# A change to a kernel

A Trainium2 kernel in raw Bass. Each change is traced through the code before it is run; then its result is given, and at the end why.

## The inputs

From the reference program:

~~~python
kernel_name = 'mk_rec_standalone_d1_rec_r8_705aee'
_drawn_inputs = setup_inputs
def setup_inputs(seed: int=0):
    np.random.seed(seed)
    _w = jnp.asarray
    def _rec_inputs():
        import jax
        import jax.numpy as jnp
        _rk = jax.random.key(seed)
        r_input = jax.random.randint(jax.random.fold_in(_rk, 1), (512, 200), 23, 149997, jnp.int32)
        return r_input
    r_input = _rec_inputs()
    def _L0_rec_setup():
        import jax, jax.numpy as jnp
        import numpy as np
        NTOKEN = 18750
        NINP = 64
        NHID = 2 * NINP
        NEDGE = 300000
        B, L = (64, 200)
        def gcn_conv(x, W, b, src, dst, n):
            h = x @ W
            deg = jnp.zeros((n,), h.dtype).at[dst].add(1.0) + 1.0
            dinv = jax.lax.rsqrt(deg)
            norm = dinv[src] * dinv[dst]
            agg = jax.ops.segment_sum(h[src] * norm[:, None], dst, num_segments=n)
            return agg + h * (dinv * dinv)[:, None] + b
        key = jax.random.key(seed)
        ks = jax.random.split(key, 8)
        def xavier(k, shape):
            scale = (2.0 / (shape[0] + shape[1])) ** 0.5
            return scale * jax.random.normal(k, shape, jnp.float32)
        emb = xavier(ks[0], (NTOKEN, NINP)).at[0].set(0.0)
        W1 = xavier(ks[1], (NINP, NHID))
        b1 = jnp.zeros((NHID,), jnp.float32)
        W2 = xavier(ks[2], (NHID, NINP))
        b2 = jnp.zeros((NINP,), jnp.float32)
        edge_index = jax.random.randint(ks[3], (2, NEDGE), 0, NTOKEN, dtype=jnp.int32).astype(jnp.int64)
        inp = jax.random.randint(ks[4], (B, L), 0, NTOKEN, dtype=jnp.int32).astype(jnp.int64)
        input_timestamp = jax.random.randint(ks[5], (B, L), 0, 37500, dtype=jnp.int32).astype(jnp.int64)
        return {'emb': emb, 'W1': W1, 'b1': b1, 'W2': W2, 'b2': b2, 'input': inp, 'input_timestamp': input_timestamp, 'edge_index': edge_index}
    _L0_rec_all = _L0_rec_setup()
    _L0_rec_in = {k: v for k, v in _L0_rec_all.items() if k in ('emb', 'W1', 'b1', 'W2', 'b2', 'input_timestamp', 'edge_index')}
    del _L0_rec_all
    return {'r_input': r_input, 'L0_rec_emb': _L0_rec_in['emb'], 'L0_rec_W1': _L0_rec_in['W1'], 'L0_rec_b1': _L0_rec_in['b1'], 'L0_rec_W2': _L0_rec_in['W2'], 'L0_rec_b2': _L0_rec_in['b2'], 'L0_rec_input_timestamp': _L0_rec_in['input_timestamp'], 'L0_rec_edge_index': _L0_rec_in['edge_index']}
def setup_inputs(seed=0):
    import zlib
    import numpy as np
    out = dict(_drawn_inputs(seed))
    spreads = {'L0_rec_b1': (0.0, 0.1), 'L0_rec_b2': (0.0, 0.1)}
    factors = {'L0_rec_emb': 8.0, 'L0_rec_W1': 8.0}
    for name, (base, spread) in spreads.items():
        noise = np.random.default_rng([zlib.crc32(name.encode()), seed]).standard_normal(out[name].shape)
        drawn = base * np.exp(spread * noise) if base else spread * noise
        out[name] = jnp.asarray(drawn.astype(out[name].dtype))
    for name, factor in factors.items():
        out[name] = (out[name] * factor).astype(out[name].dtype)
    return out
~~~

## The kernel

This version passes the check below. Parts that the changes do not touch are left out, as marked.

~~~python
import struct
from contextlib import ExitStack
import concourse.bass as bass
from concourse import mybir
ALU = mybir.AluOpType
ACT = mybir.ActivationFunctionType
AX = mybir.AxisListType
F32 = mybir.dt.float32
BF16 = mybir.dt.bfloat16
I32 = mybir.dt.int32
I16 = mybir.dt.int16
P = 128
NODES, F, HID, EDGES = 18750, 64, 128, 300000
# ... lines 14 to 23 left out
BLOCKS = -(-NODES // P)
BB = 8
NBATCH = 19
PADB = BB * NBATCH
FULLB = NODES // P
TAIL = NODES - FULLB * P
PARTS = 3
ROW = PARTS * F
ARENA = 260 * ROW
# ... lines 33 to 50 left out
SUP, SPE, WIN = 2, 74, 4
CELLS = 37
ST = SPE * CELLS
# ... lines 54 to 57 left out
PER_CELL = WIN * PER_Q
HALF_U = OU // 2
OT = 2 * SPE
BT = 8
HB = BT // 2
NB = -(-ST // BT)
GT = -(-ST // P)
# ... lines 65 to 68 left out
UR = 8
# ... lines 70 to 72 left out
PT = 2 * BT
# ... lines 74 to 82 left out
ROWTOP = SPE * SUP * P + 255
SLOT = SUP * P
NROWS = BLOCKS * P
# ... lines 86 to 90 left out
def groups_with(column):
    for groups in range(1, SPE):
# ... lines 93 to 95 left out
    return SPE
GROUPS = [groups_with(BOUNDS[q + 1] - 1) for q in range(EG)]
REACH = [min(groups * SLOT, NROWS) for groups in GROUPS]
# ... lines 99 to 101 left out
assert BOUNDS[-1] == USED and BOUNDS[EG] == EARLY_COLS
def gcn_program(nc, r_input, emb, w1, b1, w2, b2, edges, out):
    table = nc.dram_tensor("table", (PADB * P, ROW), BF16, kind="Internal").ap()
# ... lines 105 to 107 left out
    table1 = nc.dram_tensor("table1", (BLOCKS * P, ROW), BF16, kind="Internal").ap()
# ... lines 109 to 111 left out
    with ctx:
        def sb(name, shape, dt):
            return ctx.enter_context(nc.sbuf_tensor(name, shape, dt))
        def sem(name):
            return ctx.enter_context(nc.semaphore(name))
        arena = sb("arena", [P, ARENA], BF16)
        xtab = arena[:, 0:PADB * ROW]
        xtab4 = xtab.rearrange("p (b a f) -> p b a f", a=PARTS, f=F)
        acc = arena[:, PADB * ROW:PADB * ROW + 2 * PADB * F].bitcast(F32)
        acc3 = acc.rearrange("p (b f) -> p b f", f=F)
        raw = xtab.bitcast(I32)
# ... lines 123 to 126 left out
        temp = arena[:, PADB * ROW + 2 * FREE_FROM * F:PADB * ROW + 2 * FULLB * F].bitcast(F32)
# ... lines 128 to 134 left out
        o_rows = flags_at[:, 0:CELLS * PER_CELL]
# ... lines 136 to 139 left out
        qrow = own_at[:, GT * PER_CELL:GT * PER_CELL + 2 * WIN * QROW].rearrange("p (n e) -> p n e", n=2)
        tail = arena[:, PADB * ROW + 2 * PADB * F:ARENA].bitcast(F32)
# ... lines 142 to 159 left out
        oh = sb("oh", [P, max(5 * BLOCKS * HH, DEEP * BT * SUP * P)], BF16)
        grow_t = sb("grow_t", [P, max(4 * P * HH, DEEP * BT * ROW)], BF16)
        steps_oh = [grow_t[:, n * P * HH:(n + 1) * P * HH] for n in range(4)]
        block_oh = [oh[:, n * BLOCKS * HH:(n + 1) * BLOCKS * HH] for n in range(5)]
# ... lines 164 to 167 left out
        more_blocks = raw[:, MORE_AT:MORE_AT + 3 * BLOCKS * HH // 2].bitcast(BF16)
        block_oh += [more_blocks[:, n * BLOCKS * HH:(n + 1) * BLOCKS * HH] for n in range(3)]
        grow = grow_t[:, 0:DEEP * BT * ROW].rearrange("p (s e) -> p s e", s=DEEP)
        dwin = oh[:, 0:DEEP * BT * SUP * P].rearrange("p (s h e t) -> p s h e t", s=DEEP, h=HB, t=TT)
        zring = sb("zring", [P, RING, ROW], BF16)
# ... lines 173 to 188 left out
        ends = sb("ends", [P, GT, WIN], I32)
# ... lines 190 to 195 left out
        begin = sb("begin", [P, GT, WIN], I32)
        within = sb("within", [P, WIN], F32)
# ... lines 198 to 206 left out
        xpart = half[:, 0:UR * SUP * ROW // 2].bitcast(BF16).rearrange("p (n k a f) -> p n k a f", n=UR, k=SUP, a=PARTS)
        xres = res[:, :, :].rearrange("p n f -> p (n f)")[:, 0:UR * SUP * F].rearrange("p (n f) -> p n f", n=UR)
# ... lines 209 to 220 left out
        zero = sb("zero", [P, BLOCKS], BF16)
# ... lines 222 to 251 left out
        py = psum[2:4]
        by_steps, by_lanes = psum[7][:, 0:BLOCKS], psum[7][:, 256:256 + BLOCKS]
# ... lines 254 to 309 left out
        gmm = sem("gmm")
        evac = sem("evac")
# ... lines 312 to 322 left out
        x_tr = sem("x_tr")
        x_ends = sem("x_ends")
        x_oh = sem("x_oh")
        x_mm = sem("x_mm")
        x_chain = sem("x_chain")
        held = sem("held")
        setup_mm = sem("setup_mm")
        w_turned = sem("w_turned")
        w_made = sem("w_made")
        node_tr = sem("node_tr")
        node_zt = sem("node_zt")
        node_mm = sem("node_mm")
        node_x = sem("node_x")
        node_h = sem("node_h")
        rest_mm = sem("rest_mm")
        unit_sum = sem("unit_sum")
        unit_x = sem("unit_x")
        unit_hi = sem("unit_hi")
        unit_res = sem("unit_res")
# ... lines 342 to 348 stand in the diff
        picked = sem("picked")
        deal_ready = sem("deal_ready")
        deal_out = sem("deal_out")
        deal_in = sem("deal_in")
        last_in = sem("last_in")
        fill_ready = sem("fill_ready")
        filled = sem("filled")
        out_idx = sem("out_idx")
        round_done = sem("round_done")
# ... lines 358 to 364 stand in the diff
        CUT = 3 * COLS
        def cut_last():
            what, stride, src, dst, before, wide, cut = steps[-1]
            assert what == "exchange" and stride < COLS
            steps[-1] = (what, stride, src, dst, before, wide, CUT)
            return done + (0 if cut else 2)
        for k in range(1, SB + 1):
            if k == 7:
                steps.append(("sign", k - 1, cur, other, done, ALL, 0))
                done, cur, other = done + 1, other, cur
            for bit in range(k - 1, -1, -1):
                if k < 7:
                    steps.append(("two ways", (1 << bit, 1 << (k - 1 - bit)), cur, other, done, ALL, 0))
                    done, cur, other = done + 4, other, cur
                    continue
                fresh = k >= 8 and bit in (k - 1, 6)
                if fresh:
                    done = cut_last()
                    turns.append((done, cur, CHUNKS))
# ... lines 384 to 418 left out
        for i, what in enumerate(steps):
# ... lines 420 to 422 left out
        TURN_STEP = [i for i, what in enumerate(steps) if what[0] in ("from_l", "from_t", "units")]
# ... lines 424 to 426 left out
        assert TURN_STEP[LAST_TURN + 1] > DEG_AT + 6
# ... lines 428 to 432 left out
        def open_batch(sl):
            return CELLS * sl // BT
        def close_batch(sl):
            return (CELLS * (sl + 1) - 1) // BT
# ... lines 437 to 446 left out
        assert prep_at(EARLY) - 3 > RANKED
# ... lines 448 to 461 left out
        LATE = [sl for sl in range(SPE) if close_batch(sl) - 2 < LISTED]
        FETCHES = [(max(prep_at(g) - 4, 0), "rank", g, 0) for g in range(2, GT)]
        FETCHES += [(max(prep_at(g) - 1, 0), "cell", g, 0) for g in range(1, GT)]
        FETCHES += [(prep_at(g) + 2, "quarter", g, q) for g in range(1, GT) for q in range(1, WIN)]
        FETCHES += [(ROUND_AT + LIST_STEP * (u // 8) - 1, "unit", u, 0) for u in range(OU)]
        FETCHES.sort(key=lambda fetch: fetch[0])
        def planned(layer):
            due = {}
            for sl in range(SPE):
                if layer or sl not in LATE:
                    for part in range(2):
                        due.setdefault(close_batch(sl) - 2 + part, []).append(("o", sl, part))
            late = {}
            if layer == 0:
                for sl in LATE:
                    at = LISTED + 4 + LATE_STEP * LATE.index(sl)
                    late[at] = sl
                    due[at] = due.get(at, []) + [("m", sl, part) for part in range(2)]
            items = [due.get(j, []) for j in range(NB)]
            assert sum(len(now) for now in items) == OT
            return items, late
        PLAN, MINI = zip(*(planned(layer) for layer in range(2)))
        ITEMS = [[item for now in plan for item in now] for plan in PLAN]
        FIRST_ITEM = [[sum(len(now) for now in plan[:j]) for j in range(NB + 1)] for plan in PLAN]
        NI = len(ITEMS[0])
        def first_block(sl):
            return (sl - 1) % SPE * SUP
        def group_of(b):
            return (b // SUP + 1) % SPE
        def units_of(layer):
            late = {sl: at for at, sl in MINI[layer].items()}
            units = [(first_block(sl), min(SUP, BLOCKS - first_block(sl)), late[sl] + 3 if sl in late else close_batch(sl) + 2)
                     for sl in range(SPE)]
            return sorted(((b, n, min(at, NB)) for b, n, at in units), key=lambda unit: unit[2])
        UNITS = [units_of(layer) for layer in range(2)]
        NU = len(UNITS[0])
        LAG = 9
        assert all(b[2] - a[2] > LAG + 1 or b[2] == NB for a, b in zip(UNITS[0], UNITS[0][UR:]))
# ... lines 500 to 506 stand in the diff
            return 16 * (TAB1[n] + sum(len(stores(b, blocks)) for b, blocks, _ in UNITS[1][n:upto:UR]))
        def units_for(q):
            own = [u for u, (b, n, at) in enumerate(UNITS[1]) if b * P < REACH[q]]
            return max(own) + 1
        UPTO = [units_for(q) for q in range(EG)]
        STORED_AT = [UNITS[1][upto - 1][2] + 10 for upto in UPTO]
        FILL_FROM, FILL_STEP, FILLS = 20, 3, RT // FILL
        SCATTER_AT = FILL_FROM + FILL_STEP * FILLS
        TAKEN_AT = [[j for j in range(NB) for _ in PLAN[layer][j]] for layer in range(2)]
        def issued(layer):
            gathers = [(HB * STORED_AT[SET_OF[t]], t) for t in range(EARLY_COLS)] if layer else []
            scatters, fetches = [], [] if layer else list(FETCHES)
            out, i = [], 0
            for slot in range(HB * NB):
                at = slot * STEP[layer]
                half = int(at)
                if at > HB * NB - AHEAD:
                    break
                if i < NI and at >= HB * (TAKEN_AT[layer][i] - LEAD):
                    out.append((half, "rows", i, 0))
                    i += 1
                elif fetches and at >= HB * fetches[0][0]:
                    out.append((half,) + fetches.pop(0)[1:])
                elif gathers and at >= gathers[0][0]:
                    t = gathers.pop(0)[1]
                    out.append((half, "gather", t, 0))
                    if t + 1 in BOUNDS:
                        scatters += [(max(HB * SCATTER_AT, at + 10 * HB), n) for n in COLS_OF[SET_OF[t]]]
                elif scatters and at >= scatters[0][0]:
                    out.append((half, "scatter", scatters.pop(0)[1], 0))
                elif layer and i < NI and (i < RING or HB * (TAKEN_AT[layer][i - RING] + 2) <= at):
                    out.append((half, "rows", i, 0))
                    i += 1
            assert i == NI and not fetches
# ... lines 541 to 545 left out
        def units_at(layer, j):
            return [(u, b, n) for u, (b, n, at) in enumerate(UNITS[layer]) if at == j]
# ... lines 548 to 560 left out
        def bank_plan(layer):
# ... lines 562 to 574 left out
            for j in range(NB):
                for guest in guests_at(layer, j):
                    guest_at[guest] = take(j, guest, j + 4)
                for x in range(HB * j + AHEAD, HB * (j + 1) + AHEAD):
                    if x < HB * NB:
# ... lines 580 to 594 left out
        def _(sp):
# ... lines 596 to 612 left out
            for g in range(NBATCH):
                sp.wait_ge(lo_done, g + 1)
                sp.dma_start(table[g * BB * P:(g + 1) * BB * P, :].rearrange("(b p) f -> p b f", p=P),
                             xtab[:, g * BB * ROW:(g + 1) * BB * ROW].rearrange("p (b f) -> p b f", f=ROW)).then_inc(tab_out, 16)
# ... lines 617 to 627 left out
            def deal_load(lo):
                sp.wait_ge(deal_out, 32)
                n = min(WRAP, DONE8 - lo)
                sp.dma_start(deal[:, lo:lo + n],
                             bass.AP(tensor=dealt.tensor, offset=lo, ap=[[DONE8, P], [DONE8 + 1, n], [1, 1]]),
# ... lines 633 to 636 left out
            def list_load():
                sp.wait_ge(over_out, 16)
                sp.dma_start(o_rows[0:SPE, :], over[0:ST, :].rearrange("(d w) e -> d (w e)", w=CELLS)).then_inc(o_in, 16)
            def unit_out(layer, u, b, n):
                if layer == 0:
                    sp.wait_ge(unit_lo, u + 1)
                    sp.dma_start(table1[b * P:(b + n) * P, :].rearrange("(b p) f -> p b f", p=P),
                                 xpart[:, u % UR, 0:n, :, :].rearrange("p b a f -> p b (a f)")).then_inc(tab1_out[u % UR], 16)
                else:
                    sp.wait_ge(unit_x, NU + u + 1)
                    sp.wait_ge(tab1_out[u % UR], rows_out(u, u % UR))
                    for b1, n1, row in stores(b, n):
                        sp.dma_start(nodes[row:row + n1 * P, :].rearrange("(b p) f -> p b f", p=P),
                                     acc3[:, b1:b1 + n1, :]).then_inc(tab1_out[u % UR], 16)
            rows = out.rearrange("a b f -> (a b) f").rearrange("(p r t) f -> p r (t f)", p=P, t=FILL)
            def fill_part(i):
                if i == 0:
                    sp.wait_ge(tab1_out[LAST_UNIT % UR], rows_out(LAST_UNIT + 1, LAST_UNIT % UR))
                    sp.dma_start(lrow[:, :], nodes[LAST_AT:LAST_AT + 1, :].to_broadcast([P, F])).then_inc(last_in, 16)
                else:
                    sp.wait_ge(fill_ready, 1)
                    sp.dma_start(rows[:, i - 1, :], fill).then_inc(filled, 16)
            def sources_in(layer, p):
                sp.wait_ge(s_ready, layer * NP + max(p - RBUFS + 1, 0) + FREE)
                if layer == 0:
                    sp.wait_ge(rel_out, 16 * (p * PT // P + 1))
# ... lines 663 to 668 stand in the diff
                for p in range(NB):
                    if layer == 0:
                        for name, g in prep_steps(p - 6):
                            if name == "rel":
                                rel_store(g)
                        if p == LIST_AT + 1:
                            list_rows()
                        if p == LIST_AT + 5:
                            list_load()
                        if p == DEAL_AT + 7:
                            deal_store()
                        if p - DEAL_AT - 10 in range(0, 3 * len(DEALS), 3):
                            deal_load(DEALS[(p - DEAL_AT - 10) // 3])
                    for unit in units_at(layer, p - 7 - lag):
                        unit_out(layer, *unit)
                    if p % 2 == 0 and (layer == 0 or p // 2 >= RBUFS):
                        sources_in(layer, p // 2)
# ... lines 686 to 703 stand in the diff
            pool.iota(io_r[:, :], pattern=[[1, RT]], base=0, channel_multiplier=0).then_inc(iotas, 1)
            pool.iota(it_y[:, 0:1], pattern=[[1, 1]], base=0, channel_multiplier=1).then_inc(iotas, 1)
            pool.iota(iorep[:, :, :], pattern=[[1, SUP * P], [0, TT]], base=0, channel_multiplier=0,
                      allow_small_or_imprecise_dtypes=True).then_inc(iotas, 1)
            pool.iota(cell[:, :], pattern=[[P, GT]], base=0, channel_multiplier=1).then_inc(iotas, 1)
            pool.wait_ge(hist_oh, AT_ONCE // 2 + 1)
            pool.iota(sgn_t[:, 6, :], pattern=[[0, P]], base=0, channel_multiplier=0,
                      allow_small_or_imprecise_dtypes=True).then_inc(iotas, 1)
            for k in range(7, SB):
                dst, bits, q = sgn_l[:, k - 7, :], SB - 7, k - 7
                pattern = [[0, 1 << (bits - 2 - q)], [1, 2], [1, 2]] if q < bits - 1 else [[1, 2]]
                if k == 0:
                    pattern[2] = [0, 2]
                if q:
                    pattern = pattern + [[0, 1 << q]]
                pool.iota(dst, pattern=[d for d in pattern if d[1] > 1], base=0, channel_multiplier=0,
                          allow_small_or_imprecise_dtypes=True).then_inc(iotas, 1)
            flat = line.rearrange("t e -> (t e)").rearrange("(n a) -> n a", a=1)
# ... lines 722 to 740 left out
            def unit_keys(u):
                pool.wait_ge(units_ready, u // 8 + 1)
                pool.indirect_dma_start(
                    out=o_keys[0:SPE, u * UNIT:(u + 1) * UNIT], out_offset=None, in_=flat,
                    in_offset=bass.IndirectOffsetOnAxis(ap=o_pos[0:SPE, u:u + 1], axis=0)).then_inc(units_in, 16)
# ... lines 746 to 748 left out
            for q in range(1, WIN):
                quarter_rows(0, q)
            result = out.rearrange("a b f -> (a b) f")
            def early_gather(t):
# ... lines 753 to 755 left out
                if t in BOUNDS:
                    for n in range(UR):
                        pool.wait_ge(tab1_out[n], rows_out(UPTO[SET_OF[t]], n))
# ... lines 759 to 776 left out
            for layer in range(2):
                rows_of = (table, table1)[layer]
                if layer == 0:
                    pool.wait_ge(tab_out, 16 * NBATCH)
                else:
                    for n in range(UR):
                        pool.wait_ge(tab1_out[n], 16 * TAB1[n])
                listed = layer > 0
                for half, what, n, q in ISSUED[layer]:
                    if half:
                        pool.wait_ge(gmm, HB * layer * NB + half)
# ... lines 788 to 799 left out
                    else:
                        if not listed:
                            pool.wait_ge(o_sources, 1)
                            listed = True
                        kind, blk, part = ITEMS[layer][n]
                        col = part * SPE + blk
                        pool.wait_ge(zmm, layer * NI + n + 1)
                        pool.indirect_dma_start(
                            out=zring[:, n % RING, :], out_offset=None, in_=rows_of,
                            in_offset=bass.IndirectOffsetOnAxis(ap=sidx[:, col:col + 1], axis=0)).then_inc(gathered[n % RING], 16)
                if layer:
                    for n in range(UR):
                        pool.wait_ge(tab1_out[n], rows_out(NU, n))
                    for what in (late_gather, scatter):
                        for t in range(EARLY_COLS, USED):
                            what(t)
                    for q in range(QG):
                        pool.wait_ge(put[q], 2 * 16 * len(COLS_OF[q]))
                if layer == 0:
# ... lines 819 to 824 stand in the diff
                        pool.wait_ge(x_idx, t + (layer * ALL + 1))
                        pool.sem_inc(held, 1)
                        pool.indirect_dma_start(
                            out=zring[:, 0, :], out_offset=None, in_=rows_of,
                            in_offset=bass.IndirectOffsetOnAxis(ap=xsrc[:, 0:1], axis=0)).then_inc(x_got[layer], 16)
                    pool.wait_ge(x_sums, layer + 1)
                    if layer == 0:
                        for n in range(UR):
                            pool.wait_ge(tab1_out[n], 16 * TAB1[n])
# ... lines 834 to 840 stand in the diff
                                           acc3[:, b:b + n, :]).then_inc(x_out, 16)
                        pool.wait_ge(x_out, X_ROWS)
                        pool.dma_start(fill.rearrange("p (t f) -> p t f", f=F),
                                       nodes[LAST_AT:LAST_AT + 1, :].unsqueeze(1).to_broadcast([P, FILL, F])).then_inc(x_out, 16)
                        pool.wait_ge(x_out, X_ROWS + 16)
                        pool.dma_start(result.rearrange("(p r t) f -> p r (t f)", p=P, t=FILL),
                                       fill.unsqueeze(1).to_broadcast([P, RT // FILL, FILL * F])).then_inc(x_out, 16)
                        pool.wait_ge(x_out, X_ROWS + 32)
                        pool.sem_inc(round_done, 1)
                        with pool.Fori(0, RCOLS // ROUND) as r:
                            pool.wait_ge(out_idx, r + 1)
                            pool.sem_inc(held, 1)
                            for t in range(ROUND):
                                pool.indirect_dma_start(
                                    out=acc[:, t * F:(t + 1) * F], out_offset=None, in_=nodes,
                                    in_offset=bass.IndirectOffsetOnAxis(ap=oidx[:, 0, t:t + 1], axis=0)).then_inc(gathered[t // OG], 16)
                            for q in range(QG):
                                pool.wait_ge(gathered[q], (r + 1) * (16 * OG) + 16 * ring_used(2, q))
                                pool.sem_inc(held, 1)
# ... lines 860 to 869 left out
                pool.sem_inc(redone, 1)
        @block.scalar
        def _(act):
# ... lines 873 to 883 left out
            def lanes(lo, up):
                for s, n in enumerate(LANES_BY_ACT):
                    if lo <= n < up:
# ... lines 887 to 961 left out
            for layer in range(2):
                for j in range(NB + LAG):
                    if j < NB:
                        act.wait_ge(ymm, layer * NB + j + 1 - DEEP + FREE)
                        for h in range(HB):
                            act.wait_ge(gmm, HB * layer * NB + HB * j + h + 1)
                            act.activation(grow[:, (layer * NB + j) % DEEP, h * 2 * ROW:(h + 1) * 2 * ROW],
                                           psum[HALF_BANK[layer][HB * j + h][0]][:, 0:2 * ROW],
# ... lines 970 to 976 left out
                    if layer == 0:
                        for u, b, n in units_at(0, j - 3):
                            act.wait_ge(unit_x, u + 1)
                            if u >= UR:
                                act.wait_ge(tab1_out[u % UR], 16 * (u // UR))
                            act.activation(xpart[:, u % UR, 0:n, 0, :], acc3[:, b:b + n, :], ACT.Copy).then_inc(unit_hi, 1)
                        for u, b, n in units_at(0, j - 5):
                            act.wait_ge(unit_res, u + 1)
                            act.activation(xpart[:, u % UR, 0:n, 1, :], b3(xres[:, u % UR, 0:n * F]), ACT.Copy).then_inc(unit_mid, 1)
        @block.tensor
        def _(pe):
# ... lines 988 to 1018 left out
            def degrees():
                pe.wait_ge(deg_steps, 1)
                pe.matmul(psum[5][:, 0:BLOCKS], diff[:, :], stepsum[:, 0:BLOCKS], start=True, stop=True).then_inc(setup_mm, 1)
# ... lines 1022 to 1057 left out
            for n, (ready, src, units) in enumerate(turns):
# ... lines 1059 to 1076 left out
                if n == LAST_TURN:
                    assert n + 1 == NBATCH
# ... lines 1079 to 1095 left out
            def bank_free(what, n):
                if what == "half" and n >= 0:
                    pe.wait_ge(evac, HB * layer * NB + n + 1 + FREE)
                if what == "turn":
                    pe.wait_ge(targets_ready, n + 1)
                if what == "mini":
                    pe.wait_ge(mini_out, n + 1)
                if what == "over":
                    pe.wait_ge(o_sources, 1)
                if what == "flag":
                    pe.wait_ge(flag_ready, 1)
            turn_cells(0)
            many = None
            for layer in range(2):
                tab_seen = [0]
                def table_to(blk):
                    while layer and tab_seen[0] < len(PIECES) and blk >= (PIECES[tab_seen[0] - 1][1] if tab_seen[0] else 0):
                        pe.wait_ge(tab_in[tab_seen[0]], 16)
                        tab_seen[0] += 1
                out_of = {}
                for i, item in enumerate(ITEMS[layer]):
                    out_of[item] = i % OHRING
# ... lines 1118 to 1124 stand in the diff
                        mm = pe.matmul(bank[q * ROOM:(q + 1) * ROOM, t % 2 * ROW:(t % 2 + 1) * ROW],
                                       s_oh[:, j // 2 % SBUFS, (j % 2 * BT + t) * P + q * ROOM:(j % 2 * BT + t) * P + (q + 1) * ROOM],
                                       xtab[:, (w * WIN + q) * ROW:(w * WIN + q + 1) * ROW], start=True, stop=True)
                    if t % 2:
                        mm.then_inc(gmm, 1)
                def sums(sl, k):
                    return py[sl % 2][:, k * ROW:(k + 1) * ROW]
                def own_rows(sl):
                    b = first_block(sl)
                    table_to(min(b + SUP, BLOCKS) - 1)
                    pe.matmul(py[sl % 2][:, 0:SUP * ROW], ident_h[:, :], xtab[:, b * ROW:(b + SUP) * ROW], start=True, stop=False)
                def rows_in(item):
                    i = place[item]
                    pe.wait_ge(gathered[i % RING], 16 * (i // RING + 1 + ring_used(layer, i % RING)))
                    return i % RING
                def surplus(j):
                    mini = []
                    for item in PLAN[layer][j]:
                        kind, blk, n = item
# ... lines 1144 to 1151 left out
                    if mini:
                        bank, before = GUEST_BANK[layer][("mini", LATE.index(MINI[layer][j]))]
                        bank_free(*before)
                        pt = psum[bank]
                        ring = [rows_in(item) for item in mini]
                        for k in range(SUP):
                            for n, u in enumerate(ring):
                                mm = pe.matmul(pt[:, k * ROW:(k + 1) * ROW], ooh[:, out_of[mini[n]], k * P:(k + 1) * P], zring[:, u, :],
                                               start=(n == 0), stop=(n == 1))
                                if k == SUP - 1:
                                    mm.then_inc(zmm, 1)
                def scatter(j, t):
                    c = j * BT + t
                    if c >= ST:
                        return
                    sl, w = c // CELLS, c % CELLS
                    if w == 0:
                        own_rows(sl)
                    for k in range(SUP):
                        mm = pe.matmul(sums(sl, k), dwin[:, (layer * NB + j) % DEEP, t // TT, k * P:(k + 1) * P, t % TT],
                                       grow[:, (layer * NB + j) % DEEP, t * ROW:(t + 1) * ROW],
# ... lines 1173 to 1178 stand in the diff
                    if x and x % (2 * HB) == 0:
                        pe.wait_ge(s_ready, layer * NP + FREE + x // (2 * HB) + 1)
                    for t in (x % HB * 2, x % HB * 2 + 1):
                        gather(x // HB, t)
                for x in range(AHEAD):
                    gather_half(x)
                for j in range(NB):
                    pe.wait_ge(d_ready, layer * NB + j + 1)
                    if layer == 0:
                        for name, g in prep_steps(j):
                            if name == "rel":
                                turn_cells(g)
                        if j == OVER_AT:
                            pe.wait_ge(o_ready, 1)
                            pe.wait_ge(targets_ready, GT)
                            bank, before = GUEST_BANK[0][("over", 0)]
                            bank_free(*before)
                            for h in range(2):
                                mm = pe.transpose(psum[bank][:, h * SPE:(h + 1) * SPE], o_keys[0:SPE, h * P:(h + 1) * P], ident[0:SPE, 0:SPE])
# ... lines 1198 to 1205 left out
                    for x in range(HB * j + AHEAD, HB * j + AHEAD + HB):
                        if x < HB * NB:
                            gather_half(x)
                    for h in range(HB):
                        pe.wait_ge(evac, HB * layer * NB + HB * j + h + 1 + FREE)
# ... lines 1211 to 1239 left out
        def _(dve):
# ... lines 1241 to 1256 left out
            def one_hots(n):
                if n >= BLOCK_BUFS:
                    dve.wait_ge(hist_mm, n - BLOCK_BUFS + 1)
                compared(block_oh[n % BLOCK_BUFS], dhi, BLOCKS, n).then_inc(hist_oh, 1)
# ... lines 1261 to 1291 left out
            link(dve.tensor_scalar(group[:, :], group[:, :], float(SPE + 1), None, ALU.min))
            link(dve.scalar_tensor_tensor(out=cell_f[:, :], in0=group[:, :], scalar=-float(CELLS), in1=cc, op0=ALU.mult, op1=ALU.add))
            link(dve.tensor_scalar(bound[:, :], cell_f[:, :], float(WIN), 256.0, ALU.mult, ALU.add))
# ... lines 1295 to 1297 left out
            for q in range(WIN):
# ... lines 1299 to 1319 left out
            link(dve.tensor_scalar(key_b.bitcast(F32), key_a, float(SPE - 1), -float(SPE), ALU.is_equal, ALU.mult))
# ... lines 1321 to 1334 left out
            def deg_step(i):
                if i == 0:
                    dve.wait_ge(counted, 1)
                    link(dve.tensor_copy(stepsum[:, 0:BLOCKS], by_steps))
                    dve.sem_inc(deg_steps, 1)
                    note(dve.tensor_scalar(deg[:, 0:BLOCKS], by_lanes, 1.0, None, ALU.add))
                    link(dve.tensor_scalar(minus_h, ident[:, :], -1.0, None, ALU.mult))
                if i == 2:
                    dve.wait_ge(setup_mm, 4)
                    link(dve.scalar_tensor_tensor(out=deg[:, 0:BLOCKS], in0=psum[5][:, 0:BLOCKS], scalar=0.5, in1=deg[:, 0:BLOCKS],
# ... lines 1345 to 1347 left out
                if i == 4:
# ... lines 1349 to 1354 left out
                    note(dve.memset(dinv[:, BLOCKS:PADB], 0.0))
                    link(dve.tensor_scalar(dinv[:, FULLB:BLOCKS], rowf[:, :], float(TAIL), dinv[:, FULLB:BLOCKS], ALU.is_lt, ALU.mult))
# ... lines 1357 to 1385 left out
            def exchange(src, dst, stride, lo, up):
                a, b = (x[:, lo:up].rearrange("p (g t s) -> p g t s", t=2, s=stride) for x in (src, dst))
# ... lines 1388 to 1390 left out
            for i, (what, k, src, dst, before, wide, cut) in enumerate(steps):
# ... lines 1392 to 1408 left out
                elif what == "exchange":
                    for lo, up in ((0, cut), (cut, wide)) if cut else ((0, wide),):
                        if came:
                            came(lo // COLS, up // COLS)
                        exchange(src, dst, k, lo, up)
# ... lines 1414 to 1439 left out
            assert n_turn == LAST_TURN + EARLY_ROUNDS
# ... lines 1441 to 1468 left out
            def quarters(g):
                dve.wait_ge(cell_in[g % 2], 16 * (g // 2 + 1))
                for q in range(WIN - 1):
                    link(dve.tensor_scalar(beyond[:, 0:SEEN], qrow[:, g % 2, 0:SEEN], ends_f[:, WIN * g + q:WIN * g + q + 1], 0.0,
                                           ALU.is_lt, ALU.add, accum_out=within[:, q:q + 1]))
                note(dve.tensor_scalar(bad[:, g:g + 1], qrow[:, g % 2, SEEN - 1:SEEN], ends_f[:, WIN * g + WIN - 2:WIN * g + WIN - 1], None,
                                       ALU.is_lt))
                link(dve.tensor_tensor(begin[:, g, 1:WIN], within[:, 0:WIN - 1], begin[:, g, 0:1].to_broadcast([P, WIN - 1]), ALU.add))
                dve.sem_inc(quarter_ready, 1)
            def sources(g):
                rows = qrow[:, g % 2, :].rearrange("p (q e) -> p q e", e=QROW)
                end = ends_f[:, WIN * g:WIN * (g + 1)].unsqueeze(2)
                src4, after4 = (x.rearrange("p (q e) -> p q e", q=WIN) for x in (src_of, beyond[:, 0:P]))
                on4, at4 = (x.rearrange("p (q e) -> p q e", q=WIN) for x in (unit_on, unit_at))
                lead4 = rows[:, :, ROOM:QROW].rearrange("p q (u e) -> p q u e", e=UNIT)[:, :, :, 0]
                dve.wait_ge(quarter_in[g % 2], 16 * (WIN - 1) * (g // 2 + 1))
# ... lines 1485 to 1487 left out
                note(dve.tensor_copy(turn_row[:, g % 2, :].rearrange("p (q e) -> p q e", q=WIN), rows[:, :, 0:ROOM]))
                note(dve.tensor_scalar(src4, rows[:, :, 0:ROOM].bitcast(I32), 9, P - 1, ALU.logical_shift_right, ALU.bitwise_and))
                note(dve.tensor_tensor(after4, rows[:, :, 0:ROOM], end.to_broadcast([P, WIN, ROOM]), ALU.is_ge))
                note(dve.tensor_tensor(on4, lead4, end.to_broadcast([P, WIN, PER_Q]), ALU.is_lt))
                note(dve.tensor_tensor(at4, begin[:, g, :].unsqueeze(2).to_broadcast([P, WIN, PER_Q]),
                                       unit_off[:, :].unsqueeze(1).to_broadcast([P, WIN, PER_Q]), ALU.add))
                link(dve.tensor_tensor(bad[:, GT + WIN * g:GT + WIN * (g + 1)], rows[:, :, QROW - 1], ends_f[:, WIN * g:WIN * (g + 1)], ALU.is_lt))
# ... lines 1495 to 1544 left out
            def unit_round(n):
                of = o_list[0:SPE, n * 8:(n + 1) * 8]
                if n == 0:
                    dve.wait_ge(o_in, 16)
                link(dve.max(of, o_rows[0:SPE, :]))
                note(dve.tensor_copy(o_pos[0:SPE, n * 8:(n + 1) * 8], of))
                link(dve.match_replace(o_rows[0:SPE, :], of, o_rows[0:SPE, :], 0.0))
                dve.sem_inc(units_ready, 1)
                if n == ROUNDS - 1:
                    link(dve.max(top8[0:SPE, :], o_rows[0:SPE, :]))
                    link(dve.tensor_scalar(bad[0:SPE, BAD_LIST:BAD_LIST + 1], top8[0:SPE, 0:1], 0.0, None, ALU.is_gt))
            def unit_masks():
                keys_of = o_keys[0:SPE, :]
                of4 = keys_of.rearrange("p (u e) -> p u e", e=UNIT)
                ids, same = o_rows[0:SPE, 0:OU * UNIT].bitcast(I32), o_rows[0:SPE, OU * UNIT:2 * OU * UNIT]
                ids4, same4 = (x.rearrange("p (u e) -> p u e", e=UNIT) for x in (ids, same))
                live = o_rows[0:SPE, 2 * OU * UNIT:2 * OU * UNIT + OU]
                dve.wait_ge(units_in, 16 * OU)
                link(dve.tensor_scalar(ids, keys_of.bitcast(I32), 16, None, ALU.logical_shift_right))
                note(dve.tensor_scalar(live, o_list[0:SPE, :], 0.0, None, ALU.is_gt))
                link(dve.tensor_tensor(same4, ids4, ids4[:, :, 0:1].to_broadcast([SPE, OU, UNIT]), ALU.is_equal))
                link(dve.tensor_tensor(same4, same4, live.unsqueeze(2).to_broadcast([SPE, OU, UNIT]), ALU.mult))
# ... lines 1567 to 1612 left out
            assert PICK_AT > LIST_AT + 2 and FLAG_AT + 20 < NB
            dve.wait_ge(w_made, 3)
            for layer in range(2):
                def s_build(p):
                    dve.wait_ge(srow_in[p % RBUFS], 16 * (layer * len(range(p % RBUFS, NP, RBUFS)) + p // RBUFS + 1))
                    if p >= SBUFS:
                        dve.wait_ge(gmm, HB * layer * NB + 2 * HB * (p - SBUFS + 1))
                    dve.tensor_scalar(s_oh[:, p % SBUFS, :], srow[:, p % RBUFS, :], rowf[:, 0:1], None, ALU.is_equal).then_inc(s_ready, 1)
                def y_out(sl):
                    b = first_block(sl)
                    dve.tensor_reduce(acc3[:, b:b + SUP, :],
                                      py[sl % 2][:, 0:SUP * ROW].rearrange("p (k a f) -> p k f a", a=PARTS, f=F), AX.X,
                                      ALU.add).then_inc(y_evac, 1)
                def late_out(sl):
                    pt = psum[GUEST_BANK[0][("mini", LATE.index(sl))][0]]
                    b = first_block(sl)
                    dve.wait_ge(zmm, RING + max(i for i, item in enumerate(ITEMS[0]) if item[:2] == ("m", sl)) + 1)
                    link(dve.tensor_reduce(tmp[:, :, :], pt[:, 0:SUP * ROW].rearrange("p (k a f) -> p k f a", a=PARTS, f=F), AX.X, ALU.add))
                    dve.wait_ge(y_evac, sl + 1)
                    rows = acc3[:, b:b + SUP, :]
                    dve.tensor_tensor(rows, rows, tmp[:, :, :], ALU.add).then_inc(mini_out, 1)
                def taken_out(j0, j1):
                    for sl in range(SPE):
                        if j0 <= close_batch(sl) < j1:
                            y_out(sl)
# ... lines 1638 to 1640 left out
                def units_step(j):
                    for u, b, n in units_at(layer, j - 1):
                        sl = group_of(b)
                        if layer == 0 and sl in LATE:
                            dve.wait_ge(mini_out, LATE.index(sl) + 1)
                        else:
                            dve.wait_ge(y_evac, layer * SPE + sl + 1)
# ... lines 1648 to 1658 left out
                    for u, b, n in units_at(layer, j - 4):
                        dve.wait_ge(unit_hi, u + 1)
                        if u >= UR:
                            dve.wait_ge(unit_mid, u - UR + 1)
                            dve.wait_ge(unit_lo, u - UR + 1)
                        dve.tensor_tensor(b3(xres[:, u % UR, 0:n * F]), acc3[:, b:b + n, :], xpart[:, u % UR, 0:n, 0, :],
                                          ALU.subtract).then_inc(unit_res, 1)
                    for u, b, n in units_at(layer, j - 6):
                        dve.wait_ge(unit_mid, u + 1)
                        dve.wait_ge(unit_res, u + 1)
                        dve.tensor_tensor(xpart[:, u % UR, 0:n, 2, :], b3(xres[:, u % UR, 0:n * F]), xpart[:, u % UR, 0:n, 1, :],
                                          ALU.subtract).then_inc(unit_lo, 1)
                out_of = {}
                for i, item in enumerate(ITEMS[layer]):
                    out_of[item] = i % OHRING
                def item_one_hot(item):
                    kind, blk, n = item
                    col = n * SPE + blk
# ... lines 1677 to 1680 left out
                for j in range(NB):
# ... lines 1682 to 1685 left out
                    made = [P, (min((j + 1) * BT, ST) - j * BT) // TT, SUP * P, TT]
                    dve.tensor_tensor(dwin[:, (layer * NB + j) % DEEP, 0:made[1], :, :], iorep[:, :, :].unsqueeze(1).to_broadcast(made),
                                      dl_h[:, j * BT:j * BT + TT * made[1]].rearrange("p (h t) -> p h t", t=TT).unsqueeze(2)
                                      .to_broadcast(made), ALU.is_equal).then_inc(d_ready, 1)
                    units_step(j)
                    if layer == 0:
                        prepare(j)
                    if j % 2 == 0 and j // 2 + 1 < NP:
                        s_build(j // 2 + 1)
                dve.wait_ge(ymm, (layer + 1) * NB + FREE)
                taken_out(NB - DEEP, NB)
                for j in range(NB, NB + LAG):
                    units_step(j)
                if layer == 0:
                    many = dve.value_load(flag[0:1, 0:1], min_val=0, max_val=1)
                with dve.If(many >= 1):
                    def then(ins):
                        chain.add()
                        ins.then_inc(x_chain, 1)
                        dve.wait_ge(x_chain, chain.value())
                    made_x = [layer * 8 * CHUNKS]
                    def prepared(ins):
                        made_x[0] += 1
# ... lines 1709 to 1714 stand in the diff
                            dve.wait_ge(srow_in[p], 16 * (len(range(p, NP, RBUFS)) + 1))
                    else:
                        for n in range(UR):
                            dve.wait_ge(tab1_out[n], rows_out(NU, n))
                        for q in range(QG):
                            dve.wait_ge(put[q], 2 * 16 * len(COLS_OF[q]))
                    then(dve.tensor_tensor(acc3, xtab4[:, :, 0, :], xtab4[:, :, 1, :], ALU.add))
                    then(dve.tensor_tensor(acc3, acc3, xtab4[:, :, 2, :], ALU.add))
                    dve.sem_inc(x_begin, 1)
                    for c in range(CHUNKS):
                        dve.wait_ge(x_turn, layer * CHUNKS + c + 1)
                        dve.sem_inc(held, 1)
                        key = k_a[:, c * COLS:(c + 1) * COLS].bitcast(I32)
                        to = k_b[:, c * COLS:(c + 1) * COLS]
                        t0, t1, t2 = (half[:, q * COLS:(q + 1) * COLS].bitcast(I32) for q in range(3))
                        prepared(dve.tensor_copy(key.bitcast(F32), psum[c][:, :]))
                        prepared(dve.tensor_scalar(t0, key, 24, None, ALU.logical_shift_right))
                        prepared(dve.tensor_scalar(t1.bitcast(F32), t0, 1.0, float(SPE), ALU.is_equal, ALU.mult))
# ... lines 1733 to 1815 left out
~~~

## The check

Each version is built for the chip and then run in the instruction-level simulator with its race detector on. The run must end, and the outputs must be finite and agree with the reference within bounds. A version can fail by a data race, a semaphore race, a deadlock, NaN or inf, wrong values, a read of memory that it has not written, or a refusal by the build. The simulator fills memory that was never written with NaN and refuses most reads of bytes that still belong to an earlier tile.

## Change 1, to the kernel above

~~~diff
--- before.py
+++ after.py
@@ -342,7 +342,8 @@
         unit_mid = sem("unit_mid")
         unit_lo = sem("unit_lo")
         tab1_out = [sem(f"tab1_out{n}") for n in range(UR)]
-        tab_in = [sem(f"tab_in{n}") for n in range(4)]
+        tab_in = [sem(f"tab_in{n}") for n in range(8)]
+        x_base = sem("x_base")
         x_sums = sem("x_sums")
         x_out = sem("x_out")
         redone = sem("redone")
@@ -358,7 +359,7 @@
         put = [sem(f"put{q}") for q in range(QG)]
         block = ctx.enter_context(nc.Block())
         FREE = 2
-        PIECES = [(0, 37), (37, 74), (74, 110), (110, BLOCKS)]
+        PIECES = [(0, 20), (20, 40), (40, 60), (60, 80), (80, 100), (100, 116), (116, 132), (132, BLOCKS)]
         steps = []
         turns = []
         done, cur, other = 0, k_b, k_a
@@ -500,7 +501,7 @@
         def stores(b, n):
             return [(b, n, b * P)]
         NODE_ROWS = [part for b, n, _ in UNITS[1] for part in stores(b, n)]
-        X_ROWS = 64 + 16 * len(NODE_ROWS)
+        X_ROWS = 16 * len(PIECES) + 16 * len(NODE_ROWS)
         TAB1 = [(NU - n + UR - 1) // UR for n in range(UR)]
         LAST_UNIT = [u for u, (b, n, at) in enumerate(UNITS[1]) if b == FULLB][0]
         def rows_out(upto, n):
@@ -663,6 +664,18 @@
                 sp.dma_start(srow[:, p % RBUFS, :],
                              srel[p * PT:(p + 1) * PT, :].rearrange("t e -> (t e)").rearrange("(a x) -> a x", a=1)
                              .to_broadcast([P, PT * P])).then_inc(srow_in[p % RBUFS], 16)
+            def last_gather(n):
+                return (SPE - 1) * CELLS + (PIECES[n][1] - 1) // WIN
+            def piece_in(n):
+                lo, up = PIECES[n]
+                sp.wait_ge(gmm, last_gather(n) // 2 + 1)
+                for slot in range(UR):
+                    own = [u for u in range(slot, NU, UR) if UNITS[0][u][0] < up]
+                    if own:
+                        sp.wait_ge(tab1_out[slot], 16 * (own[-1] // UR + 1))
+                sp.dma_start(xtab[:, lo * ROW:up * ROW].rearrange("p (b f) -> p b f", f=ROW),
+                             table1[lo * P:up * P, :].rearrange("(b p) f -> p b f", p=P)).then_inc(tab_in[n], 16)
+            assert all(first_block(sl) >= PIECES[-1][0] for sl in range(SPE) if CELLS * sl // BT >= (SPE - 1) * CELLS // BT - 2)
             rel_store(0)
             for layer in range(2):
                 lag = LAG if layer == 0 else 4
@@ -686,18 +699,17 @@
                     if layer and p >= FILL_FROM and (p - FILL_FROM) % FILL_STEP == 0 and (p - FILL_FROM) // FILL_STEP <= FILLS:
                         fill_part((p - FILL_FROM) // FILL_STEP)
                 for j in range(NB - 7, NB + lag + 1):
+                    if layer == 0:
+                        for n in range(len(PIECES) - 1):
+                            if last_gather(n) // (HB * 2) + 1 == j:
+                                piece_in(n)
                     for unit in units_at(layer, j - lag):
                         unit_out(layer, *unit)
                 if layer == 0:
                     for p in range(RBUFS):
                         sources_in(1, p)
-                    for n in range(UR):
-                        sp.wait_ge(tab1_out[n], 16 * TAB1[n])
                     sp.wait_ge(ymm, NB + FREE)
-                    sp.wait_ge(redone, 1)
-                    for n, (lo, up) in enumerate(PIECES):
-                        sp.dma_start(xtab[:, lo * ROW:up * ROW].rearrange("p (b f) -> p b f", f=ROW),
-                                     table1[lo * P:up * P, :].rearrange("(b p) f -> p b f", p=P)).then_inc(tab_in[n], 16)
+                    piece_in(len(PIECES) - 1)
             sp.wait_ge(filled, 16 * FILLS)
         @block.gpsimd
         def _(pool):
@@ -819,6 +831,11 @@
                     pool.wait_ge(flag_ready, 1)
                     many = pool.value_load(flag[0:1, 0:1], min_val=0, max_val=1)
                 with pool.If(many >= 1):
+                    if layer == 0:
+                        for n, (lo, up) in enumerate(PIECES):
+                            pool.wait_ge(tab_in[n], 16)
+                            pool.dma_start(xtab[:, lo * ROW:up * ROW].rearrange("p (b f) -> p b f", f=ROW),
+                                           table[lo * P:up * P, :].rearrange("(b p) f -> p b f", p=P)).then_inc(x_base, 16)
                     pool.wait_ge(x_begin, layer + 1)
                     pool.dma_start(k_a.rearrange("p (q e) -> p q e", e=P), line.rearrange("(q p) e -> p q e", p=P)).then_inc(x_keys, 16)
                     with pool.Fori(0, ALL) as t:
@@ -834,7 +851,7 @@
                         for lo, up in PIECES:
                             pool.dma_start(table1[lo * P:up * P, :].rearrange("(b p) f -> p b f", p=P),
                                            xtab[:, lo * ROW:up * ROW].rearrange("p (b f) -> p b f", f=ROW)).then_inc(x_out, 16)
-                        pool.wait_ge(x_out, 64)
+                        pool.wait_ge(x_out, 16 * len(PIECES))
                     else:
                         for b, n, rows in NODE_ROWS:
                             pool.dma_start(nodes[rows:rows + n * P, :].rearrange("(b p) f -> p b f", p=P),
@@ -1118,7 +1135,7 @@
                 place = {item: i for i, item in enumerate(ITEMS[layer])}
                 def gather(j, t):
                     c = j * BT + t
-                    w = c % CELLS
+                    w = min(c, ST - 1) % CELLS
                     table_to(min(w * WIN + WIN, BLOCKS) - 1)
                     bank = psum[HALF_BANK[layer][HB * j + t // 2][0]]
                     for q in range(WIN):
@@ -1173,6 +1190,8 @@
                                        start=False, stop=(w == CELLS - 1 and k == SUP - 1))
                     if t == BT - 1 or c == ST - 1:
                         mm.then_inc(ymm, 1)
+                if layer:
+                    pe.wait_ge(redone, 1)
                 pe.wait_ge(s_ready, layer * NP + FREE + 1)
                 def gather_half(x):
                     bank_free(*HALF_BANK[layer][x][1])
@@ -1709,6 +1728,7 @@
                         ins.then_inc(x_prep, 1)
                         dve.wait_ge(x_prep, made_x[0])
                     if layer == 0:
+                        dve.wait_ge(x_base, 16 * len(PIECES))
                         for n in range(UR):
                             dve.wait_ge(tab1_out[n], 16 * TAB1[n])
                         for p in range(RBUFS):
~~~

### Trace

1. The diff, hunk by hunk.
- `tab_in` grows from 4 to 8 semaphores; `x_base` is new.
- `PIECES` goes from 4 to 8 ranges of `xtab`/`table1` blocks, with ends 20, 40, 60, 80, 100, 116, 132, 147.
- `X_ROWS` uses `16 * len(PIECES)` = 128 in place of 64.
- SP gains `last_gather`, `piece_in` and an assert.
- SP's tail loop calls `piece_in(0..6)` in layer 0; the block with the `tab1_out` and `redone` waits becomes `piece_in(7)`.
- Pool's rescue branch restores `xtab` from `table`, on `x_base`; its `x_out` wait becomes 128.
- PE's `gather` clamps the padding cells; PE waits for `redone` before layer 1.
- DVE's rescue branch waits for `x_base` 128.

2. Constants. ST = 74*37 = 2738, NB = 343, HB = 4, and gmm reaches 1372 after layer 0. `last_gather(n)` = 2701 + (up-1)//4 gives 2705, 2710, 2715, 2720, 2725, 2729, 2733, 2737. All inner ends are multiples of WIN = 4, so no window straddles two pieces. The assert selects `sl` with 37*sl//8 >= 335: sl = 72 gives 333 and sl = 73 gives 337. Only sl = 73 is tested; its first block 144 >= 132 holds.

3. Can a layer 0 gather still read piece 0 when SP overwrites it? SP waits for gmm >= 2705//2+1 = 1353. `then_inc(gmm, 1)` sits on the last matmul of each half, and half 1352 holds cells 2704 and 2705. Cell 2705 is window 4 of the last group and reads blocks 16..19. The Trainium skill's TensorE page says matmuls start and complete in program order, so all earlier reads are finished. Later cells 2706..2737 use windows 5..36. A middle piece: n = 3, cell 2720, window 19, gmm 1361, blocks 76..79, later windows from 20. n = 6: cell 2733, window 32, blocks 128..131, gmm 1367.

4. Padding cells 2738..2743 would have had windows 0..5 under the old `c % CELLS`, which are blocks being overwritten. `w = min(c, ST - 1) % CELLS` makes them all window 36, blocks 144..147. Those blocks lie in piece 7 (147 in none). Piece 7 goes after `sp.wait_ge(ymm, NB + FREE)`, which comes on the last scatter, behind every gather in PE's order. The values are unused, as `scatter` returns at `c >= ST`. Column end 148*192 is inside PADB*ROW = 152*192.

5. Other PE reads of `xtab` near the end: `own_rows(sl)` at w = 0. sl = 73 is at batch 337 and reads 144, 145; sl = 72 at batch 333 reads 142, 143; any sl >= 67 reads blocks from 132 up. sl = 66 is at batch 305, far before half 1352. sl = 0 reads 146, 147 at the start. The value of AHEAD is not printed, but it would have to exceed 100 halves to matter, against eight PSUM banks. No race here.

6. Are SP's own earlier DMA reads of `xtab` (stores to `table`) finished? Pool waits for `tab_out, 16 * NBATCH` before its row gathers, and PE waits for `gathered` of items consumed well before gmm 1353. The chain reaches SP through gmm.

7. Is `table1` complete for the rows read? For slot s, own[-1] is the last unit with b < up, and SP waits for 16*(own[-1]//8+1). Could another unit's increments fill the count? Unit u+8's store needs `unit_lo`, behind ACT's `tab1_out[u % UR] >= 16*(u//UR)`, so stores of one slot never overlap. Units start on even blocks and all inner ends are even, so none straddles. For piece 7 all units count: slot 0 last u = 72, value 160 = 16*TAB1[0].

8. Does SP wait for stores that it has not issued? Calls fall at j = last_gather//8+1: 339, 339, 340, 341, 341, 342, 342, all within range(336, 353). Before the unit calls of j, SP has issued units with at <= j-10, so 329 at j = 339 and 332 at j = 342. Piece 6 needs up to sl = 66: close_batch = 2478//8 = 309, at = 311. Piece 0 needs sl 1..10, normally at <= 52. Units in LATE have at = LISTED + 7 + LATE_STEP*index; LISTED and LATE_STEP are left out. A last late unit past 329 to 331 would hang SP; the printed lines do not show one. Unit b = 146 is in piece 7 only.

9. Does SP's gmm wait stall what PE needs? `sources_in` for layer 0 runs at even p up to 342, all in the first loop, so no source row is still owed. ACT at batch 341 handles units at 338, whose slot predecessor is more than 10 batches older by the printed assert, so at <= 327; SP had issued <= 329 before its first such wait. DVE's `unit_hi` and `unit_lo` waits hang on the same older stores. Progress continues.

10. Removed `redone` wait. What else did it hold in SP? Layer 1 source loads with p >= RBUFS wait on `s_ready`, which DVE raises after its own branch. Unit stores of layer 1 follow PE's work. PE now has `if layer: pe.wait_ge(redone, 1)`; pool increments `redone` outside the `If`, at the layer loop's depth, and that increment never depended on PE's layer 1. No cycle.

11. Layer 1 reads. `table_to(3)` waits for tab_in[0]; w = 5 has blk 23 >= 20 and waits for tab_in[1]; `own_rows(0)` has blk 146 and goes through tab_in[7]. Each `tab_in[n]` has one DMA of 16. Block 147 keeps its layer 0 contents as before, so it is written memory.

12. Rescue branch, if `many` is set. Pool waits for every `tab_in[n]`, then rewrites `xtab` from `table`, 8*16 = 128 on `x_base`. DVE waits for 128 before reading `xtab4`. SP's piece 7 needs only ymm, gmm and stores, none behind the branch. Later `table1` is written from `xtab`, so `xtab` already holds the new layer 1 rows, and PE is held by `redone`. `x_out` counts 128 for eight stores, and X_ROWS agrees. Users of `x_out` in left-out lines cannot be checked.

13. Resources. Five more semaphores against the 256 on the core, of which some are reserved; the full total cannot be formed. No SBUF or PSUM growth. The new DMAs have the same form as the old ones, with fewer blocks, on SP and Pool between DRAM and SBUF, which is legal.

14. Weighing. The riskiest new access is SP writing blocks 0..131 of `xtab` while PE is finishing layer 0. It is closed by `sp.wait_ge(gmm, last_gather(n) // 2 + 1)` together with the clamp `min(c, ST - 1)`. What remains is the unseen placing of late units (a hang) and the semaphore total. The forecast is that the version should pass.

Verdict before the run: it passes the check (chance of passing: 86 in 100).

### Result

The version passed the check.

## Why change 1 passed

A near version failed with a data race:

~~~text
RaceCondition: Single-core race (core 0)
READ(arena) without proper synchronization with prior op WRITE(arena) that updates tab_in0 to 16, but this READ only waited on tab_in0 >= 0. The prior op is SDMA packets on HWDGE queue of SP (qSPDynamicHW) engines 0,1,2,3,4,5,6,7,8,9,10,11,12,13,14,15 (#301 on engine 0).
Prior Instruction I-844 :  SP DMACopy wait:S[tab1_out7]>=32 out=[dt.bfloat16@arena_set:[[49920, 128], [192, 20], [1, 192]]] in=[dt.bfloat16@table1_set:[[192, 128], [24576, 20], [1, 192]]] queue=qSPDynamicHW mode=Copy oob_is_err=True cce_op=AluOpType.bypass single_packet=False ant_dge_precooked=True  update:S[tab_in0]+=16
[cut]
~~~

From that version to this one:

~~~diff
--- before.py
+++ after.py
@@ -1136,5 +1136,5 @@
                 def gather(j, t):
                     c = j * BT + t
-                    w = c % CELLS
+                    w = min(c, ST - 1) % CELLS
                     table_to(min(w * WIN + WIN, BLOCKS) - 1)
                     bank = psum[HALF_BANK[layer][HB * j + t // 2][0]]
~~~

The easiest place to break is SP overwriting `xtab` while PE still runs layer 0, where `table_to` waits for nothing.

Piece 0 starts after `sp.wait_ge(gmm, last_gather(n) // 2 + 1)`, which is gmm 1353. That covers cell 2705, the last real read of blocks 16 to 19. The last batch, however, also gathers padding cells 2738 to 2743, because ST is 2738 and NB*BT is 2744. `w = min(c, ST - 1) % CELLS` sends all of them to window 36. Its columns start at block 144, in the last piece, which waits for `ymm`. The Trainium skill's TensorE page says matmuls complete in program order, so one gmm count covers all earlier gathers.

The near version used `w = c % CELLS`. Cells 2738 to 2742 then read windows 0 to 4, blocks 0 to 19, in halves 1369 to 1371, all after gmm 1353. The message shows the 20-block write from `table1` that updates `tab_in0`, and an arena read that waited only on `tab_in0 >= 0`. It does not name the reader; one of these padding gathers is likely. Their products are discarded, since `scatter` returns at `c >= ST`, so the clamp removes an unordered access and changes no used value. The rule that decides the case comes from the code's counts and the message.

On a chip. No chip run of this version is shown, and a pass in the simulator leaves that open.

The trace in hindsight. The forecast was right. Step 4 decided it, with step 3: the clamp keeps padding cells out of pieces 0 to 6, exactly what the near version lacked. 

Step 8 rested on the unseen LISTED and LATE_STEP; the pass settles that no late unit hangs SP. The near message's `tab1_out7>=32` fits u = 15 as slot 7's last unit below block 20; plain group order would give u = 7 and 16, so some units there are delayed. Step 5 guessed at AHEAD, and the pass shows no race. Step 13's semaphore total also fits the build. Step 12's rescue branch stays open: nothing printed shows that the flag was set, so its `x_base` path counts as not run.

To carry over. When a reload of a buffer is moved up behind a count of its last real read, list the padding trips of the last batch too, and check which part of the buffer their wrapped index reads.
